# A change to a kernel

A Trainium2 kernel in raw Bass. Each change is traced through the code before it is run; then its result is given, and at the end why.

## The inputs

From the reference program:

~~~python
kernel_name = 'mk_xattn_ffn_d1_seqx_r4_57e658'
~~~

The reference program's inputs, by name, type and shape:

~~~text
x: float32 [4, 512, 256]
ctx_1024: float32 [4, 1601, 256]
L0_xattn_Wq: float32 [256, 256]
L0_xattn_bq: float32 [256]
L0_xattn_Wk: float32 [256, 256]
L0_xattn_bk: float32 [256]
L0_xattn_Wv: float32 [256, 256]
L0_xattn_bv: float32 [256]
L0_xattn_Wo: float32 [256, 256]
L0_xattn_bo: float32 [256]
L0_ffn_gate_w: float32 [8, 256]
L0_ffn_w_up: float32 [8, 768, 256]
L0_ffn_w_down: float32 [8, 256, 384]
L0_ffn_sg_gate: float32 [384, 256]
L0_ffn_sg_up: float32 [384, 256]
L0_ffn_sg_down: float32 [256, 384]
~~~

## The kernel

This version passes the check below. Parts that the changes do not touch are left out, as marked.

~~~python
from contextlib import ExitStack
import concourse.bass as bass
from concourse import mybir
P = 128
F32 = mybir.dt.float32
F32R = mybir.dt.float32r
BF16 = mybir.dt.bfloat16
I32 = mybir.dt.int32
ALU = mybir.AluOpType
ACT = mybir.ActivationFunctionType
AX = mybir.AxisListType
NUM_HEADS = 16
# ... lines 13 to 15 left out
DMA = 16
def build(nc, x, ctxT, wqT, bq, wkT, bk, wvT, bv, woT, bo, gwT, wupT, wdnT, sgT, suT, sdT, out):
    B, S, D = x.shape
    H = NUM_HEADS
    DK = D // H
    HG = P // 32
    NG = H // HG
    HH = P // DK
    C = D // P
    QT = S // P
    N = B * S
    T = N // P
    E = gwT.shape[1]
    HALF = sgT.shape[1]
    M = HALF // P
    TOP_K = 2
    NT = (TOP_K * N + E * (P - 1)) // P
    NT += 1 - NT % 2
    assert M == B - 1
    NJ = TOP_K * T
# ... lines 36 to 42 stand in the diff
    K_PART = (0, 1, 0, 1, 2, 0)
    ROWS = DK * len(Q_PART)
    PAIR_OF_ONES = 1.0 + 0x3F80 * 2.0 ** -23
    assert S == 512 and D == 256 and H == 2 * HH and ROWS == 96
    with ExitStack() as ctx:
        def sb(name, shape, dt=F32):
            return ctx.enter_context(nc.sbuf_tensor(name, shape, dt))
        def sem(name):
            return ctx.enter_context(nc.semaphore(name))
        xn_d = nc.dram_tensor("normed_rows", (N + P, D + WHO), F32, kind="Internal").ap()
        acc = [nc.dram_tensor(f"sum_rows{i}", (N + P, D), F32, kind="Internal").ap() for i in range(2)]
        A = ctx.enter_context(nc.psum_tensor("set_a", [P, 4, 512], F32))
        Bk = ctx.enter_context(nc.psum_tensor("set_b", [P, 4, 512], F32))
        pv_bank = Bk[:, 3, :]
        xs_all = sb("x_res", [P, T, D])
        with nc.sbuf_tensor("w_down", [P, M, E * D], F32) as wdn:
            pass
        wdn_lo = sb("w_down_lo", [P, M, E * D], F32R)
        wsg = sb("w_sg", [P, C, HALF])
        wsu = sb("w_su", [P, C, HALF])
        wsd = sb("w_sd", [P, M, D])
        gw = sb("gate_w", [P, C, 32])
        ident = sb("ident", [P, P])
        identb = sb("identb", [P, P], BF16)
        maskb = sb("maskb", [P, P], BF16)
        beforeb = sb("beforeb", [P, P], BF16)
# ... lines 69 to 73 left out
        stats = sb("stats", [P, T, 6])
        st_a = sb("st_a", [P, T])
        st_c = sb("st_c", [P, T])
        mean = sb("mean", [P, T])
        rstd = sb("rstd", [P, T])
        std = sb("std", [P, T])
# ... lines 80 to 85 left out
        with nc.sbuf_tensor("e_hT_hi", [P, 2, M, P], F32R) as e_hT_hi, \
                nc.sbuf_tensor("e_hT_lo", [P, 2, M, P], F32R) as e_hT_lo:
            pass
        moe = sb("moe", [P, MOE])
# ... lines 90 to 101 left out
        wdn_hi = sb("w_down_hi", [P, M, E * D], F32R)
# ... lines 103 to 112 left out
        pT_at = [sum(HG * (S - P * j) for j in range(k)) for k in range(QT + 1)]
        pT_all = part(pT_at[QT])
        pT = [pT_all[:, pT_at[k]:pT_at[k + 1]].rearrange("p (h q) -> p h q", h=HG) for k in range(QT)]
        qstack = part(2 * HH * S // 2).bitcast(BF16).rearrange("p (a h n) -> p a h n", a=2, h=HH)
        kstack = part(2 * HH * S // 2).bitcast(BF16).rearrange("p (a h n) -> p a h n", a=2, h=HH)
        val = part(2 * S).rearrange("p (a n) -> p a n", a=2)
        rem = part(2 * S).rearrange("p (a n) -> p a n", a=2)
        parts = part(2 * 3 * S // 2).bitcast(BF16).rearrange("p (a i n) -> p a i n", a=2, i=3)
# ... lines 121 to 123 left out
        mrows = part(S // 2).bitcast(BF16)
        vaug = part(QT * H * 32).rearrange("p (k h w) -> p k h w", k=QT, h=H)
        oT = part(NG * S).rearrange("p (g n) -> p g n", g=NG)
        attn = part(QT * D).rearrange("p (k d) -> p k d", k=QT)
        attnT = part(C * S).rearrange("p (c n) -> p c n", c=C)
        cV = part(C * S).rearrange("p (c n) -> p c n", c=C)
# ... lines 130 to 133 left out
        bv_bc = part(D)
        bo_bc = part(D)
        rc = part(QT * H).rearrange("p (k h) -> p k h", k=QT)
        bqc = part(2)
        bkc = part(2)
        zeros = part(D + WHO)
        xs = [attn, attnT.rearrange("p c (k d) -> p (c k) d", d=D)]
        parts_of(moe, MOE)
# ... lines 142 to 148 stand in the diff
        e_sg = part(2 * HALF).rearrange("p (a d) -> p a d", a=2)
        e_h = part(2 * HALF).rearrange("p (a d) -> p a d", a=2)
        e_y = xn2T[:, 0, 0:2 * D].rearrange("p (a d) -> p a d", a=2)
        y_sum = [wup[:, i, 0:T * D].rearrange("p (t d) -> p t d", t=T) for i in range(2)]
        parts_of(router, ROUTER)
        def te():
            return part(TE).rearrange("p (t e) -> p t e", e=E)
        lg, io, io8, oh1, oh2, ra, rb, rslot = (te() for _ in range(8))
        selb = part(TE // 2).bitcast(BF16).rearrange("p (t e) -> p t e", e=E)
        m1, m2, i1, i2, dl, ex, sm = (part(T) for _ in range(7))
        k128 = part(E * T).rearrange("p (e k) -> p e k", e=E)
        upto = part(E * E).rearrange("p (a b) -> p a b", a=E)
        tot, tiles_of, ends, base = (part(E) for _ in range(4))
# ... lines 162 to 168 left out
        who = part(T * WHO).rearrange("p (t i) -> p t i", t=T)
# ... lines 170 to 189 left out
        rows_in = [sem(f"rows_in{g}") for g in range(NG)]
# ... lines 191 to 196 left out
        lt_full, lt_read, lg_read, logits_full, route, d_ready, ex_ready, sel_ready = (sem(n) for n in
            ("lt_full", "lt_read", "lg_read", "logits_full", "route", "d_ready", "ex_ready", "sel_ready"))
# ... lines 199 to 201 left out
        s_up, s_sg, s_h, s_y, s_yfree = (sem(n) for n in ("s_up", "s_sg", "s_h", "s_y", "s_yfree"))
# ... lines 203 to 206 left out
        y_in = [[sem(f"y_in{i}_{c}") for c in range(B)] for i in range(2)]
# ... lines 208 to 215 left out
        def heads_in_bank(k):
            return 1 if k < 2 else min(HG, 512 // (S - k * P))
        R_JOBS = [(k, h, heads_in_pair(k)) for k in range(QT - 1, -1, -1) for h in range(0, HG, heads_in_pair(k))]
        A_GRP = len(R_JOBS)
        A_PRO = 3 + 2 * A_GRP
        A_PER = NG * A_GRP + 2 + 2 + 1 + 1
        A_ALL = A_PRO + B * A_PER - 2 * A_GRP - 3
        S_JOBS = [(k, h, heads_in_bank(k)) for k in range(QT) for h in range(0, HG, heads_in_bank(k))]
        S_N = len(S_JOBS)
        B_SLOT = S_N + 1
        SLOT = [("R", 0), ("PV", 0), ("R", 1), ("PV", 1), ("R", 2),
                ("S", 0), ("R", 3), ("S", 1), ("R", 4), ("S", 2), ("S", 3), ("R", 5), ("S", 4), ("S", 5),
# ... lines 228 to 235 stand in the diff
        A_TILES = [range(i, min(i + 3, C * QT)) for i in range(0, C * QT, 3)]
        NA = len(A_TILES)
        LN_JOB, MAX_0 = (0, 1, 2, 3), B
        B_GRP0 = B + 1
        B_ATT = B_GRP0 + B_SLOT
        B_PER = NG * B_SLOT + NA
        B_LAST = B_ATT + B * B_PER - B_SLOT - 1 - NA
        B_LN2 = [B_LAST, B_LAST + C, B_LAST + 2 * C + NA, B_LAST + 3 * C + NA]
# ... lines 244 to 258 left out
        def _(sp):
# ... lines 260 to 262 left out
            def load_ctx(b, done):
                sp.dma_start(cT[:, :, b * S:(b + 1) * S],
                             ctxT[b].rearrange("(c p) n -> p c n", p=P)[:, :, 0:S]).then_inc(done, DMA)
# ... lines 266 to 275 left out
            def stack_part(g, u, a, part):
                half, mine = g // 2, slice(g % 2 * 64, g % 2 * 64 + 64)
                heads = slice(g % 2 * HG, g % 2 * HG + HG)
                dst, order = ((qstack, Q_PART), (kstack, K_PART))[a]
                sp.wait_ge((part1_ready, part2_ready, parts_ready)[part], 2 * u + a + 1)
                for j, part_of in enumerate(order):
# ... lines 282 to 299 left out
            def batch(b, final):
                n_b = B_ATT + b * B_PER
                if not final:
                    sp.wait_ge(a_full, A_PRO + b * A_PER - 1)
                    sp.dma_start(cV, ctxT[bass.ds(b + 1, 1)].rearrange("o (c p) n -> p (o c) n", p=P)[:, :, 0:S]
                                 ).then_inc(ld_cv, DMA)
                if not final:
                    stack(0, 2 * b + 2)
                if not final:
                    sp.wait_ge(b_full, n_b + B_SLOT)
                    stack(1, 2 * b + 2)
                if final:
                    sp.wait_ge(max_in, DMA * NG * B)
# ... lines 313 to 315 left out
                    for rows in acc:
                        sp.dma_start(rows[0:N].rearrange("(t p) d -> p t d", p=P),
                                     zeros[:, 0:D].rearrange("p (o d) -> p o d", o=1).to_broadcast([P, T, D])
                                     ).then_inc(acc_zeroed, DMA)
                else:
                    stack(2, 2 * b + 3)
                    sp.wait_ge(b_full, n_b + 3 * B_SLOT)
# ... lines 323 to 330 left out
            def rows_of(dram, b):
                return dram[b * S:(b + 1) * S, 0:D].rearrange("(k p) d -> p k d", p=P)
            for b in range(B - 1):
                sp.wait_ge(xs_ready, B + b + 1)
                sp.dma_start(rows_of(xn_d, b), xn2[:, b * QT:(b + 1) * QT, :]).then_inc(xn_stored, DMA)
            sp.wait_ge(a_free, A_ALL)
            sp.wait_ge(pad_rows, DMA)
            sp.wait_ge(acc_zeroed, 2 * DMA)
            for c in range(C):
                sp.dma_start(wup[:, c, :], wupT[c * P:(c + 1) * P]).then_inc(ld_up, DMA)
# ... lines 341 to 347 stand in the diff
            sp.wait_ge(stored, DMA * 2 * B)
        @block.gpsimd
        def _(pool):
            g = nc.gpsimd
            g.memset(ident[:], 0.0).then_inc(pads, 1)
            pool.wait_ge(pads, 1)
            g.affine_select(out=ident[:], in_=ident[:], compare_op=ALU.not_equal, fill=1.0, base=0,
                            pattern=[[-1, P]], channel_multiplier=1).then_inc(consts, 1)
            g.memset(identb[:], 0.0).then_inc(pads, 1)
            g.memset(maskb[:], 0.0).then_inc(pads, 1)
            g.memset(beforeb[:], 0.0).then_inc(pads, 1)
# ... lines 359 to 361 left out
            g.affine_select(out=identb[:], in_=identb[:], compare_op=ALU.not_equal, fill=1.0, base=0,
# ... lines 363 to 365 left out
            g.affine_select(out=beforeb[:], in_=beforeb[:], compare_op=ALU.is_ge, fill=1.0, base=0,
# ... lines 367 to 376 left out
            def add_bo(b):
                rows = xs_all[:, bass.ds(b * QT, QT), :]
                g.tensor_tensor(rows, rows, bo_bc.rearrange("p (o d) -> p o d", o=1).to_broadcast([P, QT, D]),
                                ALU.add).then_inc(bo_added, 1)
            def pool_turn(signal, count):
                pool.wait_ge(signal, count)
# ... lines 383 to 392 left out
            def mask_group(n, last=False, split=None):
                if split is not None:
                    remainders(split)
                for k in range(QT):
                    if k == 2 and split is not None:
                        part3(split)
# ... lines 399 to 409 left out
            with pool.Fori(0, B - 1) as b:
                for s in range(NG):
                    mask_group(B_ATT + b * B_PER + s * B_SLOT, split={0: 2 * b + 2, 2: 2 * b + 3}.get(s))
                    if s == 1:
                        add_bo(b)
            for s in range(NG - 1):
                mask_group(B_ATT + (B - 1) * B_PER + s * B_SLOT, last=s == NG - 2)
# ... lines 417 to 419 left out
            g.iota(io, [[0, T], [1, E]], base=0, channel_multiplier=0,
                   allow_small_or_imprecise_dtypes=True).then_inc(rconsts, 1)
            g.iota(io8, [[0, T], [1, E]], base=E, channel_multiplier=0,
                   allow_small_or_imprecise_dtypes=True).then_inc(rconsts, 1)
            g.iota(k128, [[0, E], [P, T]], base=0, channel_multiplier=0,
# ... lines 425 to 431 left out
            def count(dst, pattern, base, per_partition):
                g.iota(dst, pattern, base=base, channel_multiplier=per_partition,
                       allow_small_or_imprecise_dtypes=True).then_inc(rconsts, 1)
            count(io_slot, [[1, P]], 0, 0)
            count(io_tile, [[1, NT]], 0, 0)
            count(row_of, [[0, TOP_K], [P, T]], -N, 0)
            count(io_p, [[0, 1]], 0, 1)
            count(io_np, [[0, 1]], N, 1)
# ... lines 440 to 447 left out
            def add_rows(t):
                i = SUM_OF[t]
# ... lines 450 to 465 left out
        def _(pe):
            mm, tr = nc.tensor.matmul, nc.tensor.transpose
# ... lines 468 to 476 left out
            def rowmax_scores(g, j, n, par):
# ... lines 478 to 481 left out
                for i in range(heads):
                    h = g % 2 * HG + h0 + i
                    dst = pair(A, par)[:, i // in_bank, i % in_bank * w:(i % in_bank + 1) * w]
                    mm(dst, qstack[0:ROWS, g // 2, h, k * P:w], kstack[0:ROWS, g // 2, h, 0:w],
                       start=True, stop=False)
                    last = mm(dst[:, k * P:w], identb[:], maskb[:], start=False, stop=True)
                last.then_inc(a_full, 1)
            def maxima(n, par, g_count, first=False):
# ... lines 490 to 492 left out
                for k in range(QT):
                    last = mm(bank(par)[0:3 * HG, k * P:(k + 1) * P],
                              mparts[:, k].rearrange("p i h -> p (i h)"), identb[:], start=True, stop=True)
                last.then_inc(b_full, 1)
            def scoresT(g, j, n, par):
                pe.wait_ge(b_free, n - 2)
                k, h0, heads = S_JOBS[j]
                w = S - k * P
                for i in range(heads):
                    h = g % 2 * HG + h0 + i
                    last = mm(bank(par)[:, i * w:(i + 1) * w], kstack[0:ROWS + 3, g // 2, h, k * P:(k + 1) * P],
                              qstack[0:ROWS + 3, g // 2, h, k * P:S], start=True, stop=True)
                last.then_inc(b_full, 1)
            def probs_v(g, count, k):
                if k == 0:
                    pe.wait_ge(pv_free, count)
                pe.wait_ge(p_masked, count * QT + k + 1)
                for h in range(HG):
                    last = mm(pv_bank[32 * h:32 * h + 32, k * P:S], vaug[:, k, HG * g + h, :],
# ... lines 512 to 514 left out
            def project_v(n, par, b, src=cV, tiles=range(QT)):
                if tiles[0] == 0:
                    pe.wait_ge(a_free, n - 1)
                    if src is cV:
                        pe.wait_ge(ld_cv, DMA * b)
                for k in tiles:
                    for c in range(C):
                        last = mm(pair(A, par)[:, k // 2, (k % 2) * D:(k % 2 + 1) * D],
                                  src[:, c, k * P:(k + 1) * P], wv[:, c, :], start=c == 0, stop=c == C - 1)
                if tiles[-1] == QT - 1:
                    last.then_inc(a_full, 1)
            def project(par, a, half, b):
                w, src = ((wq, xnT), (wk, cT))[a]
                for c in range(C):
# ... lines 529 to 538 stand in the diff
            pe.wait_ge(ld_k, 2 * DMA)
            project(0, 1, 0, 0)
            pe.wait_ge(b_free, 1)
            pe.wait_ge(ld_q, 3 * DMA)
            project(0, 0, 0, 0).then_inc(a_full, 1)
            project(1, 1, 1, 0)
            project(1, 0, 1, 0).then_inc(a_full, 1)
            pe.wait_ge(ld_v, DMA * 2)
            project_v(2, 2, 0, cT)
# ... lines 548 to 558 left out
            def slot(g, count, n_b, par_b, rows=None, projection=None, wait_rows=None, order=SLOT):
                at = 0
                if projection:
                    projection(*rows)
                    at = 1
                if wait_rows:
                    pe.wait_ge(*wait_rows)
                for kind, j in order:
                    if kind == "R" and rows:
                        rowmax_scores((g + 1) % NG, j, rows[0] + at + j, rows[1] + at + j)
                    elif kind == "PV":
                        probs_v((g - 1) % NG, count - 1, j)
                    elif kind == "S":
                        if j == 0 and order is FIRST:
                            pe.wait_ge(b_free, B_GRP0)
                        if j == 0:
# ... lines 575 to 580 stand in the diff
            pe.wait_ge(ld_ctx, DMA * (B - 1))
            pe.wait_ge(ld_o, DMA * 2)
            pe.wait_ge(a_free, A_PRO)
            def ln2_transposes(b):
                pe.wait_ge(xs_ready, B + b + 1)
                for c in range(C):
                    n = B_LN2[b] + c
                    pe.wait_ge(b_free, n - 2)
                    for j in range(QT):
                        last = tr(bank(n)[:, j * P:(j + 1) * P], xn2[:, b * QT + j, c * P:(c + 1) * P], ident[:])
                    last.then_inc(b_full, 1)
            def logits(b):
# ... lines 593 to 595 left out
                dst = pv_bank[:, b * P:(b + 1) * P] if b < B - 1 else A[:, 3, 0:P]
                for c in range(C):
                    for j in range(QT):
                        last = mm(dst[32 * j:32 * j + 32, :], gw[:, c, :],
                                  xn2T[:, c, b * S + j * P:b * S + (j + 1) * P], start=c == 0, stop=c == C - 1,
                                  tile_position=(0, 32 * j))
                return last
            def logits_t(b):
                return tr(A[:, 2, b * P:(b + 1) * P], lgT[:, b * P:(b + 1) * P], ident[:])
            def batch(b, final):
                n_a, par_a = A_PRO + b * A_PER, A_PRO
                n_b, par_b = B_ATT + b * B_PER, B_ATT
                count = b * NG
                def next_half(half):
                    def projection(n, par):
                        pe.wait_ge(a_free, n - 1)
                        project(par, 0, half, b + 1)
                        project(par, 1, half, b + 1).then_inc(a_full, 1)
                    return None if final else projection
                for g in range(1, NG):
                    wait_rows = ((rows_in[g + 1], DMA * 12 * (b + 1)) if g + 1 < NG else
# ... lines 617 to 623 stand in the diff
                        n_b, par_b = n_b + 1, par_b + 1
                    n_b, par_b = n_b + S_N, par_b + S_N
                if final:
                    for k in range(QT):
                        probs_v(NG - 1, count + NG - 1, k)
                    ln2_transposes(0)
                    n_b, par_b = n_b + C, par_b + C
                else:
                    slot(0, count + NG, n_b, par_b, (n_a, par_a), wait_rows=(rows_in[1], DMA * 12 * (b + 2)))
                    n_a, par_a = n_a + A_GRP, par_a + A_GRP
                    n_b, par_b = n_b + B_SLOT, par_b + B_SLOT
                pe.wait_ge(pv_free, count + NG)
                for i in range(2):
                    pe.wait_ge(a_free, n_a - 1)
                    for k in range(2):
                        for g in range(NG):
                            q = 2 * i + k
                            last = tr(pair(A, par_a)[:, k, g * P:(g + 1) * P], oT[:, g, q * P:(q + 1) * P], ident[:])
                    last.then_inc(a_full, 1)
                    n_a, par_a = n_a + 1, par_a + 1
                if not final:
                    project_v(n_a, par_a, b + 1, tiles=range(QT - 1))
                else:
                    ln2_transposes(1)
                    n_b, par_b = n_b + C, par_b + C
                pe.wait_ge(a_free, n_a)
                for tiles in A_TILES:
                    pe.wait_ge(b_free, n_b - 2)
                    for i, ck in enumerate(tiles):
                        c, k = divmod(ck, QT)
                        last = tr(bank(par_b)[:, i * P:(i + 1) * P], attn[:, k, c * P:(c + 1) * P], ident[:])
                    last.then_inc(b_full, 1)
                    n_b, par_b = n_b + 1, par_b + 1
                if final:
# ... lines 658 to 662 left out
                pe.wait_ge(b_free, n_b)
                for k in range(QT):
                    for c in range(C):
                        last = mm(pair(A, par_a)[:, k // 2, (k % 2) * D:(k % 2 + 1) * D],
                                  attnT[:, c, k * P:(k + 1) * P], wo[:, c, :], start=c == 0, stop=c == C - 1)
                last.then_inc(a_full, 1)
                if not final:
# ... lines 670 to 673 left out
            gu = [(A[:, 0, :], A[:, 1, :]), (A[:, 2, :], A[:, 3, :])]
            def shared_up(b, lo=0, hi=M):
                for m in range(lo, hi):
                    n = b * M + m
                    if n > 1:
                        pe.wait_ge(s_h, n - 1)
                    for w, dst in zip((wsg, wsu), gu[n % 2]):
                        for c in range(C):
                            last = mm(dst, w[:, c, m * P:(m + 1) * P], xn2T[:, c, bass.ds(b * S, S)],
                                      start=c == 0, stop=c == C - 1)
                    last.then_inc(s_up, 1)
            def shared_down(b):
                pe.wait_ge(s_yfree, b + 1)
                for m in range(M):
                    pe.wait_ge(s_h, b * M + m + 1)
                    for j in range(QT):
                        last = mm(Bk[:, 2 + j // 2, (j % 2) * D:(j % 2 + 1) * D], sg[:, m, j * P:(j + 1) * P],
                                  wsd[:, m, :], start=m == 0 and j % 2 == 0, stop=m == M - 1,
# ... lines 692 to 708 left out
            mm(rank, beforeb[:], selb, start=True, stop=False, skip_group_check=True)
            for s in range(1, T):
                mm(rank[:, s:T, :], onesb[:], selb[:, 0:T - s, :], start=False, stop=s == T - 1,
                   skip_group_check=True)
            for t in range(T):
                last = mm(Bk[:, 3, 0:E], onesb[:], selb[:, t, :], start=t == 0, stop=t == T - 1)
# ... lines 715 to 720 left out
            for j in range(NJ):
                last = mm(Bk[:, 0, 0:NCOL * NT], at_slot[:, j, :],
# ... lines 723 to 735 left out
            def up(t, a, e):
                pe.wait_ge(e_xTr, t + 1)
                for i in range(2):
                    for c in range(C):
                        cols = bass.ds(e * (2 * HALF) + i * HALF, HALF)
                        dst = A[:, 2 * a + i, 0:HALF]
                        mm(dst, e_xT_hi[:, a, c, :], wup_hi[:, c, cols], start=c == 0, stop=False)
                        mm(dst, e_xT_hi[:, a, c, :], wup_lo[:, c, cols], start=False, stop=False)
                        last = mm(dst, e_xT_lo[:, a, c, :], wup_hi[:, c, cols], start=False, stop=c == C - 1)
                last.then_inc(e_up, 1)
            def hidden_t(t, a, first=False):
# ... lines 747 to 749 left out
                for m in range(M):
                    last = tr(Bk[:, 1, m * P:(m + 1) * P], e_h[:, a, m * P:(m + 1) * P], ident[:])
                last.then_inc(e_ht, 1)
            def down(t, a, e):
# ... lines 754 to 757 left out
                for m in range(M):
                    mm(dst, e_hT_hi[:, a, m, :], wdn_hi[:, m, cols], start=m == 0, stop=False)
                    mm(dst, e_hT_hi[:, a, m, :], wdn_lo[:, m, cols], start=False, stop=False)
                    last = mm(dst, e_hT_lo[:, a, m, :], wdn_hi[:, m, cols], start=False, stop=m == M - 1)
# ... lines 762 to 770 left out
            pe.wait_ge(s_h, (B - 1) * M)
# ... lines 772 to 778 left out
            def slot(t, a, x, filled, more=True):
                e_down = expert(t - 3)
                if more:
                    rows_t(t + 1, 1 - a, x, filled)
                hidden_t(t - 2, a)
                e_up = expert(t)
                down(t - 3, 1 - a, e_down)
                up(t, a, e_up)
            pe.wait_ge(dn_lo, 2 * M)
            LOOPS = (NT - 4) // NX
            with pe.Fori(0, LOOPS) as i:
                for j in range(NX):
                    slot(NX * i + 3 + j, (3 + j) % 2, j, i + 2)
            for t in range(3 + NX * LOOPS, NT):
                slot(t, t % 2, (t + 1) % NX, (t + 1) // NX + 1, t + 1 < NT)
            e_last = [expert(t) for t in range(NT - 3, NT)]
            hidden_t(NT - 2, (NT - 2) % 2)
            down(NT - 3, (NT - 3) % 2, e_last[0])
            hidden_t(NT - 1, (NT - 1) % 2)
            down(NT - 2, (NT - 2) % 2, e_last[1])
            down(NT - 1, (NT - 1) % 2, e_last[2])
# ... lines 800 to 804 left out
        def _(act):
# ... lines 806 to 810 left out
            def part1(u, n, moved=None):
                if moved is not None:
                    groups, count = moved
                    for g in groups:
                        act.wait_ge(rows_in[g], DMA * 12 * count)
# ... lines 816 to 822 left out
            def ln_copy(b):
                act.wait_ge(b_full, LN_JOB[b] + 1)
                copy(xnT[:, :, b * S:(b + 1) * S], Bk[:, 0:C, :]).then_inc(b_free, 1)
            def stack_part(g, a, part):
                mine, heads = slice(g * 64, g * 64 + 64), slice(g * HG, g * HG + HG)
                dst, order = ((qstack, Q_PART), (kstack, K_PART))[a]
                act.wait_ge((part1_ready, part2_ready, parts_ready)[part], a + 1)
                for j, part_of in enumerate(order):
# ... lines 831 to 847 left out
            deviations(1, QT, T)
            for part in range(3):
                stack_part(1, 1, part)
            ln_copy(1)
            nc.scalar.activation(credit[:, 2:3], ident[:, 0:1], ACT.Exp)
            ln_copy(2)
            part1(1, 1, ((0, 1), 1))
            ln_copy(3)
            max_rows(MAX_0, B + 2, 0)
            part2(1)
            def down_hi(i):
# ... lines 859 to 865 stand in the diff
                    if rows is not None and j == MAX_AT:
                        max_rows(n, par, rows)
                        n, par = n + 1, par + 1
                    act.wait_ge(b_full, n + 1)
                    nc.scalar.activation(pT[k][:, h:h + heads, :], bank(par)[:, 0:heads * (S - k * P)],
                                         ACT.Exp).then_inc(b_free, 1)
# ... lines 872 to 879 stand in the diff
                    n = B_LN2[b] + c
                    act.wait_ge(b_full, n + 1)
                    copy(xn2T[:, c, b * S:(b + 1) * S], bank(n)).then_inc(b_free, 1)
            def p_v(g, count):
                act.wait_ge(pv_full, count + 1)
                copy(oT[:, g, :], pv_bank).then_inc(pv_free, 1)
            def batch(b, final):
# ... lines 887 to 900 stand in the diff
                    ln2_copies(0)
                    ln2_copies(1)
                    n, par = n + 2 * C, par + 2 * C
                else:
                    n, par = exps(n, par, (NG - 1, count + NG - 1), 1)
                for tiles in A_TILES:
                    act.wait_ge(b_full, n + 1)
                    w = len(tiles) * P
                    copy(attnT.rearrange("p c n -> p (c n)")[:, tiles[0] * P:tiles[0] * P + w],
                         bank(par)[:, 0:w]).then_inc(b_free, 1)
                    n, par = n + 1, par + 1
            exps(B_GRP0, B_GRP0, None, 1)
            with act.Fori(0, B - 1) as b:
                batch(b, False)
            batch(B - 1, True)
            def logits_copy(i, cols, src):
                act.wait_ge(lt_full, i + 1)
                copy(lgT[:, cols], src).then_inc(lt_read, 1)
# ... lines 919 to 924 stand in the diff
            ln2_copies(3)
# ... lines 926 to 939 stand in the diff
            for m in range(M):
                shared_silu(1, m)
            act.wait_ge(lists_ready, 1)
            act.wait_ge(who_stored, DMA)
            hi_parts(range(EARLY, EARLY + 1))
            shared_silu(2, 0)
            hi_parts(range(EARLY + 1, EARLY + 2))
            shared_silu(2, 1)
# ... lines 948 to 952 left out
            def silu(t, a):
                act.wait_ge(e_up, t + 1)
                nc.scalar.activation(e_sg[:, a, :], A[:, 2 * a, 0:HALF], ACT.Silu).then_inc(e_sgr, 1)
            def hidden_t(t, a):
                act.wait_ge(e_ht, t + 1)
                copy(e_hT_hi[:, a], Bk[:, 1, 0:M * P].rearrange("p (c n) -> p c n", c=M)).then_inc(e_hThi, 1)
            rows_t(0, 0)
            shared_silu(2, 2)
# ... lines 961 to 967 left out
            def slot(t, a):
                rows_t(t + 1, 1 - a)
                hidden_t(t - 2, a)
                silu(t, a)
            with act.Fori(0, (NT - 5) // 2) as i:
                for j in range(2):
                    slot(2 * i + 3 + j, (3 + j) % 2)
            slot(NT - 2, (NT - 2) % 2)
# ... lines 976 to 979 left out
            for m in range(M):
                shared_silu(3, m)
            o_t = out.rearrange("b (k p) d -> p (b k) d", p=P)
            for c in range(2 * B):
# ... lines 984 to 987 left out
                two = slice(2 * c, 2 * c + 2)
                nc.scalar.dma_start(o_t[:, two, :], xs_all[:, two, :]).then_inc(stored, DMA)
        @block.vector
        def _(dve):
            v = nc.vector
            def moments(i, lo, hi, seen):
# ... lines 994 to 1000 left out
                v.scalar_tensor_tensor(out=a, in0=a, scalar=0.25, in1=a, op0=ALU.mult,
                                       op1=ALU.mult).then_inc(ln_step, 1)
                v.tensor_scalar(mean_, mean_, 0.5, None, ALU.mult).then_inc(mean_done, 1)
                v.tensor_scalar(c, c, 1.0 / D, EPS, ALU.mult, ALU.add).then_inc(mean_done, 1)
# ... lines 1005 to 1010 left out
            def normalised(b, dst):
                for j in range(QT):
                    t = b * QT + j
                    last = v.tensor_scalar(dst(j), xs_all[:, bass.ds(t, 1), :], mean[:, bass.ds(t, 1)],
                                           rstd[:, bass.ds(t, 1)], ALU.subtract, ALU.mult)
# ... lines 1016 to 1020 left out
            def values(n, half, par):
                dve.wait_ge(a_full, n + 1)
                for a, (bias, scale) in enumerate(((bqc, SCALE), (bkc, 1.0))):
                    last = v.tensor_scalar(val[:, a, :], pair(A, par)[:, a, :], bias[:, half:half + 1], scale,
                                           ALU.add, ALU.mult)
# ... lines 1026 to 1045 left out
            moments(1, QT, T, T)
            def add_v(n, par):
                dve.wait_ge(a_full, n + 1)
                vv = pair(A, par).rearrange("p a (k h i) -> p (a k) h i", k=2, h=H)
# ... lines 1050 to 1059 left out
            def rowmax(j, n, par):
                k, h, heads = R_JOBS[j]
                dve.wait_ge(a_full, n + 1)
                if k:
                    src = pair(A, par)[:, :, 0:heads // 2 * (k + 1) * P].rearrange("p a (h n) -> p a h n",
                                                                                 h=heads // 2)
                    dst = mneg[:, k, h:h + heads].rearrange("p (a h) -> p a h", a=2)
                else:
                    src = pair(A, par)[:, 0, :].rearrange("p (h n) -> p h n", h=HG)
# ... lines 1069 to 1089 left out
            def batch(b, final):
                n, par = A_PRO + b * A_PER, A_PRO
                for g in range(1, NG + 1):
                    splits = g in (1, 3) and not final
                    if final and g >= NG - 1:
# ... lines 1095 to 1101 left out
                    max_parts(n, b * NG + g + 2)
                if final:
                    for i in range(2 * M):
                        down_lo(i)
                    moments(2, 0, T - QT, 2 * T - QT)
                    normalised(0, ln2_row(0)).then_inc(xs_ready, 1)
                    normalised(1, ln2_row(1)).then_inc(xs_ready, 1)
                for i in range(2):
                    dve.wait_ge(a_full, n + 1)
                    o = pair(A, par).rearrange("p k (h w) -> p k h w", w=32)
# ... lines 1112 to 1114 left out
                    v.tensor_tensor(attn[:, 2 * i:2 * i + 2, :].rearrange("p k (h i) -> p k h i", h=H),
                                    o[:, :, :, 0:DK],
                                    rci.rearrange("p k (h o) -> p k h o", o=1).to_broadcast([P, 2, H, DK]),
                                    ALU.mult).then_inc(a_free, 1)
                    n, par = n + 1, par + 1
                if not final:
                    add_v(n, par)
                    n, par = n + 1, par + 1
                if final:
# ... lines 1124 to 1126 left out
                rows = xs_all[:, bass.ds(b * QT, QT), :]
                v.tensor_tensor(rows, pair(A, par).rearrange("p a (k d) -> p (a k) d", k=2), rows,
                                ALU.add).then_inc(a_free, 1)
                dve.wait_ge(a_free, n + 1)
                for j in range(QT):
                    v.bn_stats(stats[:, bass.ds(b * QT + j, 1), :],
                               xs_all[:, bass.ds(b * QT + j, 1), :]).then_inc(st_done, 1)
            def ln2_row(b):
                return lambda j: xn2[:, b * QT + j:b * QT + j + 1, 0:D]
            with dve.Fori(0, B - 1) as b:
                batch(b, False)
# ... lines 1138 to 1143 stand in the diff
                ins.then_inc(route, 1)
                dve.wait_ge(route, steps[0])
            def over_e(col):
                return col.rearrange("p (t o) -> p t o", o=1).to_broadcast([P, T, E])
            dve.wait_ge(logits_full, 1)
# ... lines 1149 to 1158 stand in the diff
                v.tensor_tensor(rows, Bk[:, 2:4, :].rearrange("p a (k d) -> p (a k) d", k=2), rows,
                                ALU.add).then_inc(s_yfree, 1)
            link(v.tensor_reduce(m1, lg, AX.X, ALU.max))
            link(v.tensor_tensor(ra, lg, over_e(m1), ALU.is_equal))
            link(v.scalar_tensor_tensor(out=ra, in0=ra, scalar=-float(E), in1=io8, op0=ALU.mult, op1=ALU.add))
            link(v.tensor_reduce(i1, ra, AX.X, ALU.min))
            link(v.tensor_tensor(oh1, io, over_e(i1), ALU.is_equal))
            link(v.scalar_tensor_tensor(out=rb, in0=oh1, scalar=LOWEST, in1=lg, op0=ALU.mult, op1=ALU.add))
            link(v.tensor_reduce(m2, rb, AX.X, ALU.max))
            link(v.tensor_tensor(ra, rb, over_e(m2), ALU.is_equal))
            link(v.scalar_tensor_tensor(out=ra, in0=ra, scalar=-float(E), in1=io8, op0=ALU.mult, op1=ALU.add))
            link(v.tensor_reduce(i2, ra, AX.X, ALU.min))
            link(v.tensor_tensor(oh2, io, over_e(i2), ALU.is_equal))
            v.tensor_tensor(dl, m2, m1, ALU.subtract).then_inc(d_ready, 1)
            v.tensor_tensor(selb, oh1, oh2, ALU.add).then_inc(sel_ready, 1)
            for k, i_k in enumerate((i1, i2)):
                v.tensor_copy(who[:, :, TOP_K + k:TOP_K + k + 1], i_k.rearrange("p (t o) -> p t o", o=1))
            dve.wait_ge(ex_ready, 1)
            link(v.tensor_scalar(sm, ex, 1.0, None, ALU.add))
            v.reciprocal(who[:, :, 0:1], sm.rearrange("p (t o) -> p t o", o=1)).then_inc(who_ready, 1)
# ... lines 1179 to 1185 stand in the diff
            link(v.tensor_tensor(k128, tot.rearrange("p (e o) -> p e o", o=1).to_broadcast([P, E, T]), k128,
                                 ALU.is_gt))
            link(v.tensor_reduce(tiles_of, k128, AX.X, ALU.add))
            link(v.tensor_tensor(ee, tiles_of.rearrange("p (o e) -> p o e", o=1).to_broadcast([P, E, E]), upto,
                                 ALU.mult))
            link(v.tensor_reduce(ends, ee, AX.X, ALU.add))
            link(v.tensor_tensor(base, ends, tiles_of, ALU.subtract))
            v.scalar_tensor_tensor(
                out=rslot, in0=base.rearrange("p (o e) -> p o e", o=1).to_broadcast([P, T, E]), scalar=float(P),
                in1=Bk[:, 2, 0:TE].rearrange("p (t e) -> p t e", e=E), op0=ALU.mult, op1=ALU.add
# ... lines 1196 to 1199 left out
            link(v.tensor_reduce(tnum, tcmp, AX.X, ALU.add))
            link(v.tensor_scalar(expert_f[:], tnum, float(E - 1), None, ALU.min))
            v.tensor_copy(expert_of[:], expert_f[:]).then_inc(experts_known, 1)
            for k, oh in enumerate((oh1, oh2)):
                link(v.tensor_tensor(oh, oh, rslot, ALU.mult))
                link(v.tensor_reduce(slotf[:, k, :], oh, AX.X, ALU.add))
            shared_h(0, 1)
            link(v.tensor_scalar(slot_hi, slotf, 1.0 / P, -0.5 + 0.5 / P, ALU.mult, ALU.add))
# ... lines 1208 to 1219 stand in the diff
                for j in js:
                    k, t = divmod(j, T)
                    last = v.tensor_scalar(at_slot[:, j, :], io_slot, slot_lo[:, k, t:t + 1], None, ALU.is_equal)
                return last
            def lo_part(i):
                dve.wait_ge(up_hi, i + 1)
                v.tensor_tensor(piece(wup_lo, i), piece(wup, i), piece(wup_hi, i), ALU.subtract).then_inc(up_lo, 1)
            hot_slots(range(0, T))
            shared_y(0)
            hot_slots(range(T, T + T // 2))
            shared_h(1, 0)
            hot_slots(range(T + T // 2, NJ)).then_inc(hot_built, 1)
            shared_h(1, 1)
            lo_part(0)
            shared_h(1, 2)
# ... lines 1235 to 1242 left out
            shared_h(2, 0)
            lo_part(3)
            lo_part(EARLY)
            shared_h(2, 1)
# ... lines 1247 to 1250 left out
            def weights(t, x, first=False):
# ... lines 1252 to 1254 left out
                v.scalar_tensor_tensor(out=both, in0=e_x[:, x, D + TOP_K:D + WHO], scalar=expert_f[:, bass.ds(t, 1)],
                                       in1=e_x[:, x, D:D + TOP_K], op0=ALU.is_equal, op1=ALU.mult).then_inc(e_w2, 1)
                dve.wait_ge(e_w2, t + 1)
                v.tensor_reduce(weight_of[:, bass.ds(t, 1)], both, AX.X, ALU.add).then_inc(e_wr, 1)
            def hidden(t, a):
                dve.wait_ge(e_sgr, t + 1)
                v.tensor_tensor(e_h[:, a, :], A[:, 2 * a + 1, 0:HALF], e_sg[:, a, :], ALU.mult).then_inc(e_hr, 1)
            def hidden_lo(t, a):
                dve.wait_ge(e_hThi, t + 1)
                v.tensor_tensor(e_hT_lo[:, a], Bk[:, 1, 0:M * P].rearrange("p (c n) -> p c n", c=M),
                                e_hT_hi[:, a], ALU.subtract).then_inc(e_hTr, 1)
            def result(t, a, free=None):
                if free is not None:
                    dve.wait_ge(*free)
                dve.wait_ge(e_yf, t + 1)
                v.tensor_scalar(e_y[:, a, :], Bk[:, 2, 0:D], weight_of[:, bass.ds(t, 1)], None,
                                ALU.mult).then_inc(e_yr, 1)
            def freed(t):
                i = SUM_OF[t - 2]
# ... lines 1274 to 1277 left out
            shared_h(2, 2)
# ... lines 1279 to 1291 left out
            def slot(t, a, x, free):
                rows_lo(t + 1, 1 - a)
                weights(t + 1, x)
                hidden_lo(t - 2, a)
                result(t - 3, 1 - a, free)
                hidden(t, a)
            for t in range(3, 5):
                slot(t, t % 2, (t + 1) % NX, None)
            LOOPS = (NT - 7) // NX
            with dve.Fori(0, LOOPS) as i:
                for j in range(NX):
                    slot(NX * i + 5 + j, (5 + j) % 2, (6 + j) % NX, (added[j % 2], DMA * (2 * i + j // 2 + 1)))
            for t in range(5 + NX * LOOPS, NT - 1):
                slot(t, t % 2, (t + 1) % NX, freed(t - 3))
            hidden_lo(NT - 3, (NT - 3) % 2)
            result(NT - 4, (NT - 4) % 2, freed(NT - 4))
            hidden(NT - 1, (NT - 1) % 2)
            hidden_lo(NT - 2, (NT - 2) % 2)
            result(NT - 3, (NT - 3) % 2, freed(NT - 3))
            hidden_lo(NT - 1, (NT - 1) % 2)
            result(NT - 2, (NT - 2) % 2, freed(NT - 2))
            result(NT - 1, (NT - 1) % 2, freed(NT - 1))
            def add_sum(i, at, ready):
                dve.wait_ge(*ready)
# ... lines 1316 to 1326 stand in the diff
                rows = xs_all[:, (B - 1) * QT + 2 * i:(B - 1) * QT + 2 * i + 2, :]
                v.tensor_tensor(rows, Bk[:, 2 + i, :].rearrange("p (k d) -> p k d", k=2), rows,
                                ALU.add).then_inc(s_yfree, 1)
def kernel(x, ctx_1024, L0_xattn_Wq, L0_xattn_bq, L0_xattn_Wk, L0_xattn_bk, L0_xattn_Wv, L0_xattn_bv,
           L0_xattn_Wo, L0_xattn_bo, L0_ffn_gate_w, L0_ffn_w_up, L0_ffn_w_down, L0_ffn_sg_gate,
           L0_ffn_sg_up, L0_ffn_sg_down):
    import numpy as np
    import concourse.bacc as bacc
# ... lines 1335 to 1354 left out
    aps = {k: nc.dram_tensor(f"in_{k}", a.shape, mybir.dt.from_np(a.dtype), kind="ExternalInput").ap()
           for k, a in arrays.items()}
    out = nc.dram_tensor("out", x.shape, mybir.dt.from_np(np.dtype(x.dtype)), kind="ExternalOutput").ap()
# ... lines 1358 to 1360 left out
~~~

## The check

Each version is built for the chip and then run in the instruction-level simulator with its race detector on. The run must end, and the outputs must be finite and agree with the reference within bounds. A version can fail by a data race, a semaphore race, a deadlock, NaN or inf, wrong values, a read of memory that it has not written, or a refusal by the build. The simulator fills memory that was never written with NaN and refuses most reads of bytes that still belong to an earlier tile. The race detector takes semaphore waits and drains, with what follows from them, as order. Queue order serves between TensorE's matmuls and transposes, except in the row-tile case below; on another engine it does not order a compute instruction's write after an earlier compute instruction's read, whatever the distance. It also counts as data races, when nothing orders them, two engines on one PSUM bank and 32-partition quadrant, reads included; two matmuls from different row tiles of one tiling mode into one bank and quadrant; and two Pool instructions in which different Q7 cores both read or both write the same 16 partitions, the cores being counted from each operand's start partition. A wait on an engine's compute instruction covers its earlier compute instructions. Most reads of SBUF or PSUM bytes last written under another tensor's name are refused, padding included.

## Change 1, to the kernel above

~~~diff
--- before.py
+++ after.py
@@ -36,7 +36,7 @@
     NCOL = 2
     NX = 4
     WHO = 2 * TOP_K
-    SUM_OF = [t % 2 for t in range(NT - 1)] + [1]
+    SUM_OF = [t % 2 for t in range(NT)]
     SUMS = [[SUM_OF[:t].count(i) for t in range(NT + 1)] for i in range(2)]
     SCALE = float(DK) ** -0.5
     Q_PART = (0, 0, 1, 1, 0, 2)
@@ -142,7 +142,7 @@
         xn2 = part(T * D).rearrange("p (t d) -> p t d", t=T)
         xn2T = part(C * N).rearrange("p (c n) -> p c n", c=C)
         sg = part(M * S).rearrange("p (m n) -> p m n", m=M)
-        lgT = sg[:, 0, :]
+        lgT = sg[:, M - 1, :]
         TE = T * E
         parts_of(moe, MOE)
         part(2 * 2 * M * P)
@@ -228,8 +228,12 @@
                 ("S", 6), ("S", 7), ("PV", 2), ("PV", 3), ("S", 8), ("MAX", 0), ("S", 9), ("S", 10)]
         assert A_ALL % 2 == 0
         MAX_AT = 9
-        FIRST = [("R", 0), ("R", 1), ("R", 2), ("S", 0), ("R", 3), ("S", 1), ("R", 4), ("S", 2), ("R", 5)]
+        FIRST = [("R", 0), ("BUSY", 14), ("R", 1), ("BUSY", 22), ("R", 2), ("S", 0), ("R", 3), ("S", 1), ("R", 4), ("S", 2), ("R", 5)]
         FIRST += [(kind, n) for kind, n in SLOT if kind == "MAX" or kind == "S" and n > 2]
+        LAST = [("PV", 0), ("PV", 1), ("BUSY", 14), ("S", 0), ("S", 1), ("S", 2)]
+        for j, turns in ((3, 4), (4, 5), (5, 4), (6, 4), (7, 4)):
+            LAST += [("BUSY", turns), ("S", j)]
+        LAST += [("PV", 2), ("PV", 3), ("S", 8), ("BUSY", 4), ("S", 9), ("BUSY", 8), ("S", 10)]
         for order in (SLOT, FIRST):
             assert [n for kind, n in order if kind == "R"] == list(range(A_GRP))
             assert [n for kind, n in order if kind == "S"] == list(range(S_N))
@@ -341,7 +345,7 @@
             sp.wait_ge(who_ready, TOP_K)
             sp.dma_start(xn_d[0:N, D:D + WHO].rearrange("(t p) i -> p t i", p=P), who).then_inc(who_stored, DMA)
             sp.wait_ge(e_up, NT)
-            for i in range(2):
+            for i in (1, 0):
                 sp.wait_ge(added[i], DMA * SUMS[i][NT])
                 for b in range(B):
                     sp.dma_start(y_sum[i][:, b * QT:(b + 1) * QT, :], rows_of(acc[i], b)).then_inc(y_in[i][b], DMA)
@@ -529,10 +533,12 @@
                     last = mm(pair(A, par)[:, a, :], w[:, c, half * P:(half + 1) * P],
                               src[:, c, bass.ds(b * S, S)], start=c == 0, stop=c == C - 1)
                 return last
+            def busy(where, turns):
+                for _ in range(turns):
+                    mm(where, identb[:], beforeb[:], start=True, stop=True)
             def keep_busy(turns):
                 with pe.Fori(0, turns):
-                    for _ in range(8):
-                        mm(pv_bank[:, 0:P], identb[:], beforeb[:], start=True, stop=True)
+                    busy(pv_bank[:, 0:P], 8)
             pe.wait_ge(consts, 4)
             keep_busy(8)
             ln_transposes(0)
@@ -575,6 +581,8 @@
                             pe.wait_ge(max_in, DMA * (count + 1))
                         skip = 1 if rows and j >= MAX_AT else 0
                         scoresT(g, j, n_b + j + skip, par_b + j + skip)
+                    elif kind == "BUSY":
+                        busy(pv_bank[:, 0:P] if order is FIRST else A[:, 3, 0:P], j)
                     elif kind == "MAX" and rows:
                         maxima(n_b + MAX_AT, par_b + MAX_AT, count + 2)
             slot(0, 0, B_GRP0, B_GRP0, (3 + A_GRP, 3 + A_GRP), wait_rows=(rows_in[1], DMA * 12), order=FIRST)
@@ -617,7 +625,8 @@
                                  (rows_in[0], DMA * 12 * (b + 2)) if not final else None)
                     projection = next_half(g // 2) if g != 2 else None
                     rows = None if final and g == 3 else (n_a, par_a)
-                    slot(g, count + g, n_b, par_b, rows, projection, wait_rows)
+                    slot(g, count + g, n_b, par_b, rows, projection, wait_rows,
+                         LAST if final and g == NG - 1 else SLOT)
                     if rows is not None:
                         jobs = A_GRP + (projection is not None)
                         n_a, par_a = n_a + jobs, par_a + jobs
@@ -859,7 +868,7 @@
                 if i == 0:
                     act.wait_ge(ld_dn, DMA * M)
                 copy(down_piece(wdn_hi, i), down_piece(wdn, i)).then_inc(dn_hi, 1)
-            def exps(n, par, pv=None, rows=None, split=None, down={}):
+            def exps(n, par, pv=None, rows=None, split=None):
                 for j, (k, h, heads) in enumerate(S_JOBS):
                     if pv and j == MAX_AT:
                         p_v(*pv)
@@ -872,8 +881,6 @@
                     n, par = n + 1, par + 1
                     if split is not None and (k, h + heads) == (1, HG):
                         part2(split)
-                    if j in down:
-                        down_hi(down[j])
                 return n, par
             def ln2_copies(b):
                 for c in range(C):
@@ -887,14 +894,16 @@
                 n, par = B_ATT + b * B_PER, B_ATT
                 n_a = A_PRO + b * A_PER
                 count = b * NG
+                if final:
+                    for i in range(2 * M):
+                        down_hi(i)
                 for g in range(1, NG):
                     u = None
                     if g != 2 and not final:
                         u, job = (2 * b + 2, n_a) if g == 1 else (2 * b + 3, n_a + 2 * A_GRP + 1)
                         part1(u, job, ((2, 3), b + 1) if g == 1 else ((0, 1), b + 2))
                     n, par = exps(n, par, (g - 1, count + g - 1),
-                                  None if final and g == NG - 1 else (g + 1) % NG, u,
-                                  {3: 2 * g - 2, 7: 2 * g - 1} if final else {})
+                                  None if final and g == NG - 1 else (g + 1) % NG, u)
                 if final:
                     deviations(2, 0, T - QT)
                     p_v(NG - 1, count + NG - 1)
@@ -919,6 +928,11 @@
             ln2_copies(2)
             logits_copy(0, slice(0, S - P), pv_bank[:, 0:S - P])
             deviations(3, T - QT, T)
+            gate = [A[:, 0, :], A[:, 2, :]]
+            def shared_silu(b, m):
+                act.wait_ge(s_up, b * M + m + 1)
+                nc.scalar.activation(sg[:, m, :], gate[(b * M + m) % 2], ACT.Silu).then_inc(s_sg, 1)
+            shared_silu(0, 0)
             act.wait_ge(xs_ready, 2 * B)
             nc.scalar.dma_start(xn_d[(B - 1) * S:N, 0:D].rearrange("(k p) d -> p k d", p=P),
                                 xn2[:, (B - 1) * QT:T, :]).then_inc(xn_stored, DMA)
@@ -926,14 +940,10 @@
             logits_copy(1, slice(S - P, S), A[:, 3, 0:P])
             act.wait_ge(d_ready, 1)
             nc.scalar.activation(ex, dl, ACT.Exp).then_inc(ex_ready, 1)
-            gate = [A[:, 0, :], A[:, 2, :]]
-            def shared_silu(b, m):
-                act.wait_ge(s_up, b * M + m + 1)
-                nc.scalar.activation(sg[:, m, :], gate[(b * M + m) % 2], ACT.Silu).then_inc(s_sg, 1)
             def hi_parts(pieces):
                 for i in pieces:
                     copy(piece(wup_hi, i), piece(wup, i)).then_inc(up_hi, 1)
-            for m in range(M):
+            for m in range(1, M):
                 shared_silu(0, m)
             act.wait_ge(ld_up, DMA * C)
             hi_parts(range(0, EARLY))
@@ -1138,6 +1148,11 @@
             batch(B - 1, True)
             moments(3, T - QT, T, 2 * T)
             normalised(3, ln2_row(3)).then_inc(xs_ready, 1)
+            def shared_h(b, m):
+                dve.wait_ge(s_sg, b * M + m + 1)
+                up_ = (A[:, 1, :], A[:, 3, :])[(b * M + m) % 2]
+                v.tensor_tensor(sg[:, m, :], up_, sg[:, m, :], ALU.mult).then_inc(s_h, 1)
+            shared_h(0, 0)
             steps = [0]
             def link(ins):
                 steps[0] += 1
@@ -1149,10 +1164,6 @@
             dve.wait_ge(rconsts, 11)
             v.tensor_copy(lg, A[:, 2, :].rearrange("p (t w) -> p t w", w=32)[:, :, 0:E]).then_inc(lg_read, 1)
             dve.wait_ge(lg_read, 1)
-            def shared_h(b, m):
-                dve.wait_ge(s_sg, b * M + m + 1)
-                up_ = (A[:, 1, :], A[:, 3, :])[(b * M + m) % 2]
-                v.tensor_tensor(sg[:, m, :], up_, sg[:, m, :], ALU.mult).then_inc(s_h, 1)
             def shared_y(b):
                 dve.wait_ge(s_y, b + 1)
                 rows = xs_all[:, bass.ds(b * QT, QT), :]
@@ -1179,7 +1190,6 @@
             dve.wait_ge(who_ready, 1)
             v.tensor_tensor(who[:, :, 1:2], ex.rearrange("p (t o) -> p t o", o=1), who[:, :, 0:1],
                             ALU.mult).then_inc(who_ready, 1)
-            shared_h(0, 0)
             dve.wait_ge(rank_full, 1)
             v.tensor_copy(tot, Bk[:, 3, 0:E]).then_inc(rank_read, 1)
             dve.wait_ge(rank_read, 1)
@@ -1208,12 +1218,12 @@
             link(v.scalar_tensor_tensor(out=slot_lo, in0=slot_hi, scalar=-float(P), in1=slotf,
                                         op0=ALU.mult, op1=ALU.add))
             v.tensor_scalar(own_lo, slot_lo, -1.0, io_p, ALU.mult, ALU.add)
+            shared_h(0, 2)
             def per_row(col):
                 return col.rearrange("p k (t o) -> p (k t) o", o=1).to_broadcast([P, NJ, NT])
             link(v.tensor_tensor(in_tile, per_row(slot_hi),
                                  io_tile.rearrange("p (o t) -> p o t", o=1).to_broadcast([P, NJ, NT]),
                                  ALU.is_equal))
-            shared_h(0, 2)
             v.tensor_tensor(at_tile[:, :, 0, :], in_tile, per_row(row_of), ALU.mult)
             v.tensor_tensor(at_tile[:, :, 1, :], in_tile, per_row(own_lo), ALU.mult)
             def hot_slots(js):
@@ -1316,11 +1326,11 @@
                 v.tensor_tensor(xs_all[:, at, :], xs_all[:, at, :], y_sum[i][:, at, :], ALU.add).then_inc(y_added, 1)
             for m in range(M):
                 shared_h(3, m)
-                add_sum(0, slice(m * QT, (m + 1) * QT), (y_in[0][m], DMA))
-            add_sum(0, slice(T - QT, T), (y_in[0][B - 1], DMA))
+                add_sum(1, slice(m * QT, (m + 1) * QT), (y_in[1][m], DMA))
+            add_sum(1, slice(T - QT, T), (y_in[1][B - 1], DMA))
             for c in range(2 * B):
                 dve.wait_ge(y_added, c // 2 + 1)
-                add_sum(1, slice(2 * c, 2 * c + 2), (y_in[1][c // 2], DMA))
+                add_sum(0, slice(2 * c, 2 * c + 2), (y_in[0][c // 2], DMA))
             dve.wait_ge(s_y, B)
             for i in range(2):
                 dve.wait_ge(y_added, B + 2 * (B - 1) + i + 1)
~~~

### Trace

**Step 1: the diff, hunk by hunk.**
- `SUM_OF`: tile NT-1 moves to `acc[(NT-1) % 2]`. `SUMS` is recomputed.
- `lgT`: from `sg[:, 0, :]` to `sg[:, M - 1, :]`.
- `FIRST`, `LAST`: new "BUSY" entries and a new order.
- SP tail: `for i in (1, 0)` over `added`, `acc`, `y_sum`, `y_in`.
- `busy` helper. The slot branch writes `pv_bank[:, 0:P]` (Bk bank 3) under FIRST, else `A[:, 3, 0:P]`. The final g=3 slot takes LAST.
- ACT: the six `down_hi` calls move to the start of the final batch (`wdn`, `wdn_hi`, `dn_hi`).
- ACT: `shared_silu(0, 0)` moves before the `xs_ready` wait.
- DVE: `shared_h(0, 0)` moves before the router. `shared_h(0, 2)` moves before `in_tile`.
- DVE tail: sum 1 is added first, then sum 0.

**Step 2: sums.** NT is odd by `NT += 1 - NT % 2`, so NT-1 is even and the last tile now goes to sum 0. Is `e_y` reuse still guarded? `freed(NT-1)` reads `SUM_OF[NT-3]`, which is 0 before and after. The loop form uses `added[j % 2]` with j from 0, for tiles far from the end, so its values hold. The accumulate into `acc[0]` for NT-1 must follow that for NT-3. `add_rows` starts `i = SUM_OF[t]` and its wait is left out, but tile NT-3 reached the same sum after NT-5 by that same function. SP waits `DMA * SUMS[i][NT]` from the recomputed table, so both totals match.

**Step 3: tail.** B=4, T=16, M=3. The first loop adds sum 1 to rows 0..3, 4..7, 8..11, then 12..15, each waiting on `y_in[1][m]`, giving `y_added` 1..4. The second adds sum 0 to pairs c=0..7 after `y_added >= c // 2 + 1` and `y_in[0][c // 2]`. c=0 needs 1 and c=7 needs 4. The old structure had the same counts. SP loads sum 1 first, which matches. `y_sum[i]` are separate slices of `wup`. Addition order changes only rounding.

**Step 4: FIRST's BUSY.** `busy` multiplies `identb` by `beforeb` in bf16, 128 columns into PSUM, which is legal. `pe.wait_ge(consts, 4)` precedes, and the same product already ran in `keep_busy`. Does anyone else use Bk bank 3 then? `ln_copy` reads `Bk[:, 0:C, :]`, banks 0 and 1. The `bank` definition is left out, but jobs wait on `b_free` n-2, the spacing of three rotating banks, and `probs_v` holds `pv_bank` open across S jobs, which requires them to be elsewhere. The first `probs_v` comes in the next slot, later on the same PE queue. ACT reads the bank only after `pv_full`. The FIRST asserts filter kinds "R" and "S", so "BUSY" does not break them.

**Step 5: LAST's order.** S_JOBS has 4 jobs for k=0, 4 for k=1, 2 for k=2 and 1 for k=3, so 11. LAST names S 0,1,2, 3..7, 8, 9, 10 and PV 0..3. `rows` is None there, so R and MAX did nothing before, and `skip` is 0 both ways. ACT waits `pv_full` at j=9. PV 3 stands before S 8, so the wait can be met.

**Step 6: LAST's BUSY on A bank 3.** The first BUSY 14 comes before S 0, and so before `pe.wait_ge(max_in, ...)`. DVE's `rowmax` for group 3 read A pairs in slot 2. Could it still be reading? In slot 2 `rows` is set, so ("MAX", 0) calls `maxima` on `mparts`, which DVE forms in `max_parts` after all six rowmax jobs of the group. The wait inside `maxima` is left out, but it must cover `mparts`, the product of those reads. A wait on a DVE instruction covers its earlier ones. Slot 3 follows on PE. No projection exists when final, so no other A job is outstanding. The next A writer is the `oT` transpose on PE itself, and DVE reads only after its `a_full`. No accumulation group is open in A bank 3, while PV's open group is in Bk bank 3, which BUSY does not touch here.

**Step 7: `down_hi`.** The count stays 6, with i=0 waiting `ld_dn`. Could that load depend on ACT's progress inside the final batch? The issuer is left out. Formerly i=0 ran at g=1, j=3, so only four exponentials lie between the places. DVE's `down_lo` follows through `dn_hi`, which now rises sooner. `wdn_hi` is an allocation whose predecessor lines are left out. If it shares bytes with `cT`, the last `cT` read was the g=3 projection of the previous iteration, and `part1` waits on that projection's `a_full` chain before the final batch. Nothing printed shows a conflict.

**Step 8: `shared_silu(0, 0)` earlier.** It waits `s_up >= 1`. ACT afterwards does `ln2_copies(3)` and `logits_copy(1)`, which PE needs for the last logits. If PE issued `shared_up(0, 0, 1)` only after `logits(3)`, ACT and PE would wait on each other. The call site is left out. The signature `shared_up(b, lo=0, hi=M)` serves a split, and m=0 uses A banks 0 and 1 while the logits use 2 and 3, which fits an early m=0. DVE's xs_ready for b=3 depends on `deviations(3)`, which ACT does before the silu. DVE's `shared_h(0, 0)` comes after `normalised(3)`, so it holds nothing that PE needs before m=0.

**Step 9: `sg` bytes.** `sg[:, 0]` is written before the logits finish, and `lgT` is now `sg[:, 2]`, disjoint. Is `sg[:, 2]` overwritten while PE transposes it? `shared_silu(0, 2)` waits `s_up >= 3`. `shared_up` for m=2 waits only `s_h >= 1`, which now comes early, but m=1 comes before it on PE and writes A banks 2 and 3. Those hold the transposed logits that DVE reads, and n=1 has no `s_h` wait, so its separation from that read never rested on `shared_h(0, 0)`. Thus m=1 follows `logits_t`, and m=2 too. Older attention data under `sg` was read by PE before the `b_full` counts that `ln2_copies(2)` waits on.

**Step 10: banks and the other moves.** Silu reads bank 0 after PE finished, and `shared_h` reads bank 1 after `s_sg`. PE's next write to banks 0 and 1 waits `s_h >= 1`. `logits(3)` is in bank 3. The `s_sg` and `s_h` sequences stay m=0, 1, 2. With `shared_h(0, 2)` moved, `own_lo` is still before the linked `in_tile`, whose wait covers it before `at_tile` reads it.

**Step 11: weighing.** No printed line gives a fault. The riskiest new access is BUSY into `A[:, 3, 0:P]`, closed by `maxima(n_b + MAX_AT, ...)` in the slot before. The remaining doubt is a deadlock, should PE's first `shared_up` sit after the last logits. The forecast is a pass.

Verdict before the run: it passes the check (chance of passing: 80 in 100).

### Result

The version passed the check. It also gave the right result on a Trainium2 chip.

## Why change 1 passed

A near version failed with a data race:

~~~text
RaceCondition: Single-core race (core 0)
WRITE(moe) without proper synchronization with prior op READ(moe) which is PE instruction #1568, but this WRITE is only synchronized with PE instructions through #1567.
Prior Instruction I-2351 :  PE Matmult wait:S[lt_read]>=1 out=[dt.float32@set_a_set+1024:[[2048, 128], [1, 128]]] in=[dt.float32@ident_set:[[128, 128], [1, 128]], dt.float32@moe_set+8192:[[9984, 128], [1, 128]]] start_tensor_calc=True stop_tensor_calc=True is_transpose=True tile_size=(128, 128) tile_position=(0, 0) 
[cut]
~~~

From that version to this one:

~~~diff
--- before.py
+++ after.py
@@ -143,5 +143,5 @@
         xn2T = part(C * N).rearrange("p (c n) -> p c n", c=C)
         sg = part(M * S).rearrange("p (m n) -> p m n", m=M)
-        lgT = sg[:, 0, :]
+        lgT = sg[:, M - 1, :]
         TE = T * E
         parts_of(moe, MOE)
~~~

The place that could most easily break is the logits scratch. `shared_silu(0, 0)` and `shared_h(0, 0)` now write `sg[:, 0]` early, around the time when the logits go through `lgT`. `lgT = sg[:, M - 1, :]` puts the logits in `sg[:, 2]`, which no early write touches.

The near version differs only in `lgT = sg[:, 0, :]`. Its message names a PE transpose into `set_a_set+1024`, which is `A[:, 2, 0:128]`, reading `moe_set+8192`. `xn2` and `xn2T` take 4096 elements each, so 8192 is the start of `sg[:, 0]`. That is `logits_t` for b=0. The write is not named; it is likely the early silu, which waits only `s_up` at 1, or the early `shared_h`. It is ordered with PE only through #1567, one short of the read, #1568.

With the change, `lgT` starts at 8192 + 1024 = 9216. Its next writer, `shared_silu(0, 2)`, comes on ACT after `act.wait_ge(d_ready, 1)`. DVE raises `d_ready` after `dve.wait_ge(logits_full, 1)`. The increment of `logits_full` is left out.

The code fixes the addresses. The check's rule, that a write needs a semaphore path from an earlier read on another engine, decides the case.

The trace in hindsight. The forecast was right. Step 9 decided it: `sg[:, 0]` and `lgT` in `sg[:, 2]` are "disjoint". Step 9 inferred "m=1 follows `logits_t`" from a call site left out and missed the printed `act.wait_ge(d_ready, 1)` before `shared_silu(0, 2)`. Step 11 ranked the BUSY write above this risk. Steps 6, 7 and 8 rested on left-out lines: the wait in `maxima`, the issuer of the `wdn` load and its allocation neighbours, and the place of the first `shared_up`. The pass settles the doubts about a deadlock and about a race on A bank 3 for the simulator, and the chip run gave the right result.

To carry over. When a write into a shared buffer is moved ahead of a later phase, check which views alias the same slice and which semaphore orders that write after their last reader; for a relocated view, find the next writer of its new slice too.
